# Later scheduling of the spectral-coefficient setup in the first spectrum body, with matching wait positions on PE, ACT and DVE

A Trainium2 kernel in raw Bass, reviewed for correctness before it was run.

## The reference

~~~python
import numpy as np
import jax
import jax.numpy as jnp
def _softmax(x, axis=-1):
    return jax.nn.softmax(x, axis=axis)
def _gelu(x):
    return jax.nn.gelu(x, approximate=True)
def _silu(x):
    return jax.nn.silu(x)
def _sigmoid(x):
    return jax.nn.sigmoid(x)
def _layernorm(x, axis=-1, eps=1e-05):
    m = jnp.mean(x, axis=axis, keepdims=True)
    v = jnp.var(x, axis=axis, keepdims=True)
    return (x - m) / jnp.sqrt(v + eps)
def _scatter_add(tgt, idx, src, axis=0):
    return tgt.at[idx].add(src)
def _segment_sum(src, seg, n):
    return jax.ops.segment_sum(src, seg, n)
kernel_name = 'mk_adj_preln_d2_adj_r2_2fbaab'
def setup_inputs(seed: int=0):
    np.random.seed(seed)
    _w = jnp.asarray
    def _rec_inputs():
        import jax
        import jax.numpy as jnp
        _gk = jax.random.key(seed)
        x = -0.0005207 + 1.001 * jax.random.normal(jax.random.fold_in(_gk, 1), (4096, 128), jnp.float32)
        _a = jax.random.bernoulli(jax.random.fold_in(_gk, 2), 0.00390625, (4096, 4096))
        _a = jnp.logical_or(_a, jnp.swapaxes(_a, -1, -2))
        _a = jnp.logical_or(_a, jnp.eye(4096, dtype=bool))
        _af = _a.astype(jnp.float32)
        _af = _af * jax.random.uniform(jax.random.fold_in(_gk, 3), (4096, 4096), jnp.float32, 0.05, 5.41998)
        adj = _af
        return (x, adj)
    x, adj = _rec_inputs()
    def _L0_gnn_setup():
        import jax, jax.numpy as jnp
        import numpy as np
        N = 4096
        C = 128
        key = jax.random.key(seed)
        k1, k2, k3 = jax.random.split(key, 3)
        x = jax.random.normal(k1, (N, C), dtype=jnp.float32)
        evals = jax.random.uniform(k2, (N,), dtype=jnp.float32)
        evecs = jax.random.normal(k3, (N, N), dtype=jnp.float32)
        t = jnp.ones((1,), dtype=jnp.float32)
        return {'x': x, 'evals': evals, 'evecs': evecs, 't': t}
    _L0_gnn_all = _L0_gnn_setup()
    _L0_gnn_in = {k: v for k, v in _L0_gnn_all.items() if k in ('evals', 't')}
    del _L0_gnn_all
    def _L1_gnn_setup():
        import jax, jax.numpy as jnp
        import numpy as np
        N = 4096
        D = 128
        CUTOFF = 1.0
        MU = 1.0
        SIGMA = 0.5
        def sensitivity(r, mu, sigma):
            return jnp.exp(-(1.0 / r - 1.0 / mu) ** 2 / (2.0 * sigma * sigma))
        key = jax.random.key(seed)
        k_z, k_d, k_w = jax.random.split(key, 3)
        z = jax.random.normal(k_z, (N, D), dtype=jnp.float32)
        dist_matrix = jax.random.uniform(k_d, (N, N), dtype=jnp.float32) * 2.0 + 0.05
        W = jax.random.normal(k_w, (D, D), dtype=jnp.float32)
        B = jnp.zeros((D,), dtype=jnp.float32)
        return {'z': z, 'dist_matrix': dist_matrix, 'W': W, 'B': B}
    _L1_gnn_all = _L1_gnn_setup()
    _L1_gnn_in = {k: v for k, v in _L1_gnn_all.items() if k in ('W', 'B')}
    del _L1_gnn_all
    return {'x': x, 'adj': adj, 'L0_gnn_evals': _L0_gnn_in['evals'], 'L0_gnn_t': _L0_gnn_in['t'], 'L1_gnn_W': _L1_gnn_in['W'], 'L1_gnn_B': _L1_gnn_in['B']}
def reference(x, adj, L0_gnn_evals, L0_gnn_t, L1_gnn_W, L1_gnn_B):
    import jax
    import jax.numpy as jnp
    def _L0_gnn_ref(x, evals, evecs, t):
        import jax, jax.numpy as jnp
        import numpy as np
        N = 4096
        C = 128
        t_eff = jnp.clip(t[0], 1e-08, None)
        x_spec = jnp.einsum('nk,nc->kc', evecs, x)
        coefs = jnp.exp(-evals * t_eff)[:, None]
        out = jnp.einsum('nk,kc->nc', evecs, coefs * x_spec)
        return out
    def _L1_gnn_ref(z, dist_matrix, W, B):
        import jax, jax.numpy as jnp
        import numpy as np
        N = 4096
        D = 128
        CUTOFF = 1.0
        MU = 1.0
        SIGMA = 0.5
        def sensitivity(r, mu, sigma):
            return jnp.exp(-(1.0 / r - 1.0 / mu) ** 2 / (2.0 * sigma * sigma))
        msg = z @ W + B
        sens = sensitivity(dist_matrix, MU, SIGMA)
        weights = jnp.where(dist_matrix < CUTOFF, sens, 0.0)
        return weights @ msg
    h = jnp.maximum(_layernorm(x, axis=-1), 0.0)
    x = x + _L0_gnn_ref(h, L0_gnn_evals, adj, L0_gnn_t)
    h = jnp.maximum(_layernorm(x, axis=-1), 0.0)
    x = x + _L1_gnn_ref(h, adj, L1_gnn_W, L1_gnn_B)
    return x
_drawn_inputs = setup_inputs
def setup_inputs(seed=0):
    import zlib
    import numpy as np
    out = dict(_drawn_inputs(seed))
    spreads = {'L1_gnn_B': (0.0, 0.8)}
    factors = {'L1_gnn_W': 8.0}
    for name, (base, spread) in spreads.items():
        noise = np.random.default_rng([zlib.crc32(name.encode()), seed]).standard_normal(out[name].shape)
        drawn = base * np.exp(spread * noise) if base else spread * noise
        out[name] = jnp.asarray(drawn.astype(out[name].dtype))
    for name, factor in factors.items():
        out[name] = (out[name] * factor).astype(out[name].dtype)
    return out
~~~

## The kernel before

This version passed the check below.

Parts that the change does not touch are left out, as marked.

~~~python
import concourse.bass as bass
from concourse import mybir
from contextlib import ExitStack
def adjacency_diffusion_message_kernel(nc: bass.Bass, x_in: bass.AP, adj: bass.AP, evals: bass.AP, t_in: bass.AP,
                                       w_in: bass.AP, b_in: bass.AP, out: bass.AP):
    fp32 = mybir.dt.float32
    ALU = mybir.AluOpType
    ACT = mybir.ActivationFunctionType
    P = 128
    N, C = x_in.shape
    BLOCKS = 4
    ROWS = BLOCKS * P
    TILES = 8
    COLS = TILES * P
    CHUNKS = N // ROWS
    STRIPS = N // COLS
    UNITS = CHUNKS * STRIPS
    BODY = 8
    BODIES = UNITS // BODY
    SPECTRUM, DIFFUSE, MESSAGE, DRAIN = range(4)
    N_W = {SPECTRUM: 3, DIFFUSE: 2, MESSAGE: 3}
    FIRST_W = {DIFFUSE: 0, SPECTRUM: 2, MESSAGE: 5}
    STORED = FIRST_W[MESSAGE]
    GROUPS = TILES // 2
    QUADS = 4
    B32 = 32
    R_BLOCKS = ROWS // B32
    RING = 4
    LOADS = UNITS // RING
    MSG_LAG = 4
    AHEAD = 3
    EPS = 1e-5
    T_MIN = 1e-8
    R_TINY = float(2.0 ** -30)
    SIGN_OFF = 0x7FFFFFFF
    assert FIRST_W[SPECTRUM] == N_W[DIFFUSE] == 2 and TILES * B32 * QUADS == COLS
    assert STORED == N_W[SPECTRUM] + N_W[DIFFUSE] and STORED + N_W[MESSAGE] == TILES
    TURNED = N_W[SPECTRUM]
# ... lines 39 to 43 left out
    w_dram = nc.dram_tensor("weights_t", [CHUNKS, STRIPS, P, STORED, ROWS], fp32).ap()
    ctx = ExitStack()
    with ctx:
        def sb(name, shape):
            return ctx.enter_context(nc.sbuf_tensor(name, shape, fp32))
        def sem(name):
            return ctx.enter_context(nc.semaphore(name))
# ... lines 51 to 53 left out
        MSG_COLS = 4 * B32
        BACK = STORED - 1
        E_PART = R_BLOCKS * MSG_COLS
# ... lines 57 to 64 left out
        STAGE_AT = (8, 11)
        MAG_AT = {SPECTRUM: (None, None, 14, 17), DIFFUSE: (20, 24, 26, 30), MESSAGE: (8, 11, 0, 20)}
        WEIGHT_AT = {SPECTRUM: (20, 23, 26, 29), DIFFUSE: (22, 14, 17, 28), MESSAGE: (3, 24, 14, 17)}
# ... lines 68 to 96 left out
        ps = ctx.enter_context(nc.psum_tensor("ps", [P, 8, 512], fp32))
# ... lines 98 to 258 left out
            nc.gpsimd.memset(tiny_sb[:, :], R_TINY).then_inc(eps_ready, 1)
            nc.gpsimd.memset(eps_sb[:, :], EPS).then_inc(eps_ready, 1)
            nc.gpsimd.memset(ident[:, :], 0.0).then_inc(ident_ready, 1)
            pool.wait_ge(ident_ready, 1)
            nc.gpsimd.affine_select(out=ident[:, :], in_=ident[:, :], compare_op=ALU.not_equal, fill=1.0, base=0,
                                    pattern=[[-1, P]], channel_multiplier=1).then_inc(ident_ready, 1)
        @block.scalar
        def _(act):
            def copy_unit(phase, b, first, j):
                if late(phase, first, j, 4) != SPECTRUM:
                    return
                jj = (j - 4) % BODY
                bb = b if j >= 4 else (BODIES - 1 if first else b - 1)
                if not (phase == SPECTRUM and first and j < 6):
                    act.wait_ge(w_stored[(jj - 2) % RING], 16 * (BODY // RING * bb + (jj - 2) // RING + 1))
                for t in range(TURNED):
                    act.wait_ge(turned, TURNED * (BODY * bb + jj) + t + 1)
                    nc.scalar.activation(stage(jj % 2)[:, t * ROWS:(t + 1) * ROWS], ps[:, turn_bank(jj, t), :],
                                         ACT.Copy).then_inc(copied, 1)
            def mag_unit(phase, b, first, j):
                u = BODY * b + j
                act.wait_ge(diffuse_turned, GROUPS * u + 1)
                if first and j < RING:
                    act.wait_ge(turned, TURNED * (UNITS - RING + j + 1))
                else:
                    act.wait_ge(weight_done, UNITS + u - RING + 1)
                nc.scalar.activation(mag(DIFFUSE, j % RING), from_adj(DIFFUSE)[:, j % 2],
                                     ACT.Abs).then_inc(abs_done, 1)
            def ln_unit(phase, b, first, j):
                ph = late(phase, first, j, 1)
                if ph not in (SPECTRUM, DIFFUSE, MESSAGE):
                    return
                g = count(phase, b, j) - 1
                slot = (j - 1) % RING
                if ph == SPECTRUM:
                    act.wait_ge(mag_done, g + 1)
                elif ph == DIFFUSE:
                    act.wait_ge(abs_done, g - UNITS + 1)
                else:
                    act.wait_ge(mag_done, g - UNITS + 1)
                old = late(phase, first, j, 1 + RING)
                bb = b if j >= 1 + RING else (b - 1 if not first else BODIES - 1)
                loads = BODY // RING * bb + ((j - 1 - RING) % BODY) // RING + 1
                if ph == old == SPECTRUM:
                    act.wait_ge(turned, TURNED * (g - RING + 1))
                elif ph == old == DIFFUSE:
                    act.wait_ge(w_stored[slot], 16 * (LOADS + loads))
                elif old == SPECTRUM:
                    if slot in (0, 3):
                        act.wait_ge(turned, TURNED * (UNITS - 2 if slot == 0 else UNITS))
                    else:
                        act.wait_ge(weight_done, UNITS - 2 + slot)
                elif old == DIFFUSE and slot == 0:
                    act.wait_ge(diffuse_done, GROUPS * UNITS)
                elif old == DIFFUSE and slot == 1:
                    act.wait_ge(weight_done, 2 * UNITS - 1)
                elif old == DIFFUSE:
                    act.wait_ge(w_stored[slot - 1], 16 * 2 * LOADS)
                elif old == MESSAGE:
                    act.wait_ge(message_done, g - RING - MESSAGE * UNITS + 1)
                nc.scalar.activation(weight(ph, slot), mag(ph, slot), ACT.Ln,
                                     bias=tiny_sb[:, :]).then_inc(ln_done, 1)
            def square_unit(phase, b, first, j):
                ph = late(phase, first, j, 2)
                if ph not in (SPECTRUM, DIFFUSE, MESSAGE):
                    return
                g = count(phase, b, j) - 2
                slot = (j - 2) % RING
                act.wait_ge(z_done, g + 1)
                nc.scalar.activation(weight(ph, slot), mag(ph, slot), ACT.Square).then_inc(sq_done, 1)
            def inv_unit(phase, b, first, j):
                ph = late(phase, first, j, 1)
                if ph not in (SPECTRUM, DIFFUSE, MESSAGE):
                    return
                g = count(phase, b, j) - 1
                slot = (j - 1) % RING
                act.wait_ge(ln_done, g + 1)
                nc.scalar.activation(weight(ph, slot), weight(ph, slot), ACT.Exp,
                                     scale=-1.0).then_inc(inv_done, 1)
            def exp_unit(phase, b, first, j):
                ph = late(phase, first, j, 2)
                if ph not in (SPECTRUM, DIFFUSE, MESSAGE):
                    return
                g = count(phase, b, j) - 2
                slot = (j - 2) % RING
                act.wait_ge(sq_done, g + 1)
                nc.scalar.activation(weight(ph, slot), weight(ph, slot), ACT.Exp,
                                     scale=-2.0).then_inc(exp_done, 1)
            def rstd_start(n, par):
                act.wait_ge(mv_done, n + 1)
                if not isinstance(n, int) or n >= 2:
                    act.wait_ge(rstd_done, n - 1)
                nc.scalar.activation(ln_var[:, par], mv[:, par, :, 1], ACT.Ln,
                                     bias=eps_sb[:, :]).then_inc(lnvar_done, 1)
                act.wait_ge(lnvar_done, n + 1)
                nc.scalar.activation(rstd0[:, par], ln_var[:, par], ACT.Exp, scale=-0.5).then_inc(rstd0_done, 1)
            def period(phase, b, first, j):
                if phase == SPECTRUM and first and j + 1 < CHUNKS:
                    rstd_start(j + 1, (j + 1) % 2)
                strip = ended_strip(phase, b, first)
                if strip is not None and j == 0:
                    act.wait_ge(spectrum_used, BODY * (strip + 1))
                    nc.scalar.activation(spec_t[:, :, :].rearrange("p t (q j) -> p q t j", q=QUADS),
                                         ps[:, 0:2, :].rearrange("p a (q t j) -> p (a q) t j", q=2, t=TILES),
                                         ACT.Copy).then_inc(spec_copied, 1)
                for ph, chunk, step in tails(phase, b, first, j):
                    n = chunk + (CHUNKS if ph == MESSAGE else 0)
                    if (ph, step) in ((DIFFUSE, 1), (MESSAGE, 4)):
                        par = parity(j, step)
                        if ph == DIFFUSE:
                            act.wait_ge(diffuse_done, GROUPS * STRIPS * (chunk + 1))
                        else:
                            act.wait_ge(message_done, STRIPS * (chunk + 1))
                        act.wait_ge(acc_turned, n)
                        nc.scalar.activation(acc_t[:, :], ps[:, par, :], ACT.Copy).then_inc(acc_copied, 1)
                    if (ph, step) == (DIFFUSE, 4):
                        par = parity(j, step)
                        act.wait_ge(h2_turned, chunk + 1)
                        nc.scalar.activation(
                            h2_t[:, :, :].rearrange("p t (a q j) -> p a q t j", a=2, q=2)[:, par],
                            ps[:, tail_bank(ph, par), :].rearrange("p (q t j) -> p q t j", q=2, t=TILES), ACT.Relu).then_inc(h2t_ready, 1)
                    if (ph, step) == (MESSAGE, 6):
                        act.wait_ge(out_ready, chunk + 1)
                        act.dma_start(out_chunks[chunk], x[:, chunk]).then_inc(out_stored, 16)
                copy_unit(phase, b, first, j)
                ln_unit(phase, b, first, j)
                square_unit(phase, b, first, j)
                inv_unit(phase, b, first, j)
                exp_unit(phase, b, first, j)
                if phase == DIFFUSE:
                    mag_unit(phase, b, first, j)
                for ph, chunk, step in tails(phase, b, first, j):
                    if (ph, step) == (DIFFUSE, 2):
                        rstd_start(CHUNKS + chunk, parity(j, step))
                if phase == SPECTRUM and first and j == 2:
                    act.wait_ge(ev_transposed, 1)
                    act.wait_ge(t_ready, 1)
                    nc.scalar.activation(coef[:, :], ps[:, 2, 0:N // P], ACT.Exp, scale=t_neg[:, :])\
                        .then_inc(coef_ready, 1)
            nc.scalar.preload_act_table_set("natural_log_exp_and_others")
            act.wait_ge(eps_ready, 2)
            rstd_start(0, 0)
            for k in range(STRIPS):
                act.dma_start(ev_rows[k * TILES:(k + 1) * TILES, :].rearrange("t (q j) -> t q j", q=QUADS),
                              ev_quads[k]).then_inc(small_here, 16)
            act.dma_start(t_sb[:, :], t_in.partition_broadcast(P)).then_inc(small_here, 16)
            act.dma_start(w_sb[:, :], w_in).then_inc(small_here, 16)
            act.dma_start(b_sb[:, :], b_in.partition_broadcast(P)).then_inc(small_here, 16)
            bodies(act, SPECTRUM, period)
            bodies(act, DIFFUSE, period)
            bodies(act, MESSAGE, period)
            bodies(act, DRAIN, period, 7)
            act.wait_ge(out_stored, 16 * CHUNKS)
        @block.vector
        def _(dve):
            def diffuse_turn(b, first, j, q):
                u = BODY * b + j
                if q == 0:
                    dve.wait_ge(unit_here[j % RING],
                                16 * (LOADS + QUADS * (BODY // RING * b + j // RING + 1)))
                if not (first and j < 2):
                    dve.wait_ge(diffuse_done, GROUPS * (u - 2) + q + 1)
                if q == 0 and first and j == 1:
                    dve.wait_ge(weight_done, UNITS - 2)
                if q == 0 and not (first and j < 2):
                    dve.wait_ge(z_done, UNITS + u - 1)
                src = unit_quads[:, j % RING, :, 2 * q * B32:(2 * q + 2) * B32].rearrange("p r (t i) -> p t r i", t=2)
                dst = adj_t[:, j % 2, 2 * q:2 * q + 2, :].rearrange("p t (r i) -> p t r i", i=B32)
                nc.vector.transpose(dst, src).then_inc(diffuse_turned, 1)
            def message_turn(b, first, j):
                dve.wait_ge(unit_here[j % RING],
                            16 * (LOADS + QUADS * (LOADS + BODY // RING * b + j // RING + 1)))
                if first and j < 2:
                    dve.wait_ge(diffuse_done, GROUPS * (UNITS - 1 + j))
                dve.wait_ge(z_done, 2 * UNITS + BODY * b + j - 1)
                nc.vector.transpose(
                    adj_t[:, j % 2, w_tiles(MESSAGE), :].rearrange("p t (r i) -> p t r i", i=B32),
                    unit_msg[:, j % RING, :, MSG_COLS - N_W[MESSAGE] * B32:MSG_COLS]
                    .rearrange("p r (t i) -> p t r i", i=B32)).then_inc(message_turned, 1)
            def mag_unit(phase, b, first, j):
                u = BODY * b + j
                dst = mag(phase, j % RING)
                if not (phase == SPECTRUM and first and j < RING):
                    dve.wait_ge(weight_done, count(phase, b, j) - RING + 1)
                if phase == SPECTRUM:
                    if first and j == 0:
                        for i in range(BLOCKS - 1):
                            dve.wait_ge(first_here[i], 16)
                    dve.wait_ge(unit_here[j % RING], 16 * (BODY // RING * b + j // RING + 1))
                    dst = dst.rearrange("p (t bq j) -> p t bq j", t=N_W[SPECTRUM], j=B32)
                    src = unit_tiles[:, j % RING, FIRST_W[SPECTRUM]:FIRST_W[MESSAGE]]
                else:
                    dve.wait_ge(message_turned, u + 1)
                    if first and j < 2:
                        for i in range(RING):
                            dve.wait_ge(w_stored[i], 16 * LOADS)
                    if first and j == 2:
                        dve.wait_ge(diffuse_done, GROUPS * UNITS)
                    if first and j == 3:
                        dve.wait_ge(w_stored[0], 16 * 2 * LOADS)
                    src = from_adj(phase)[:, j % 2]
                nc.vector.tensor_scalar(dst.bitcast(mybir.dt.int32), src.bitcast(mybir.dt.int32), SIGN_OFF, None,
                                        ALU.bitwise_and).then_inc(mag_done, 1)
            def z_unit(phase, b, first, j):
                ph = late(phase, first, j, 1)
                if ph not in (SPECTRUM, DIFFUSE, MESSAGE):
                    return
                g, slot = count(phase, b, j) - 1, (j - 1) % RING
                dve.wait_ge(inv_done, g + 1)
                if ph == SPECTRUM:
                    rows = [(unit_tiles[:, slot, FIRST_W[SPECTRUM] + t],
                             *(buf(ph, slot)[:, t * ROWS:(t + 1) * ROWS].rearrange("p (bq j) -> p bq j", j=B32)
                               for buf in (mag, weight))) for t in range(N_W[SPECTRUM])]
                else:
                    rows = [(from_adj(ph)[:, (j - 1) % 2], mag(ph, slot), weight(ph, slot))]
                for r, z, inv in rows:
                    last = nc.vector.scalar_tensor_tensor(out=z, in0=r, scalar=1.0, in1=inv, op0=ALU.subtract,
                                                          op1=ALU.mult)
                last.then_inc(z_done, 1)
            def mask_unit(phase, b, first, j):
                ph = late(phase, first, j, 3)
                if ph not in (SPECTRUM, DIFFUSE, MESSAGE):
                    return
                g, slot = count(phase, b, j) - 3, (j - 3) % RING
                dve.wait_ge(exp_done, g + 1)
                nc.vector.scalar_tensor_tensor(out=weight(ph, slot), in0=mag(ph, slot), scalar=0.0,
                                               in1=weight(ph, slot), op0=ALU.is_lt,
                                               op1=ALU.mult).then_inc(weight_done, 1)
            def ln_stats(n, par, rows):
                nc.vector.memset(newton[:, par, 1:2], 0.0)
                for i in range(BLOCKS):
                    last = nc.vector.bn_stats(bn[:, par, i], rows[:, i])
                last.then_inc(bn_done, 1)
                dve.wait_ge(bn_done, n + 1)
                nc.vector.memset(newton[:, par, 0:1], 0.0)
                for i in range(BLOCKS):
                    last = nc.vector.bn_aggr(mv[:, par, i], bn[:, par, i])
                last.then_inc(mv_done, 1)
            def ln_apply(n, par, rows, centred):
                dve.wait_ge(rstd0_done, n + 1)
                nc.vector.tensor_tensor(newton[:, par], rstd0[:, par], rstd0[:, par], ALU.mult).then_inc(nr1_done, 1)
                dve.wait_ge(nr1_done, n + 1)
                nc.vector.scalar_tensor_tensor(out=newton[:, par], in0=mv[:, par, :, 1], scalar=EPS,
                                               in1=newton[:, par], op0=ALU.add, op1=ALU.mult).then_inc(nr2_done, 1)
                dve.wait_ge(nr2_done, n + 1)
                nc.vector.tensor_scalar(newton[:, par], newton[:, par], -0.5, 1.5, ALU.mult, ALU.add)\
                    .then_inc(nr3_done, 1)
                dve.wait_ge(nr3_done, n + 1)
                nc.vector.tensor_tensor(rstd[:, par], newton[:, par], rstd0[:, par], ALU.mult).then_inc(rstd_done, 1)
                dve.wait_ge(rstd_done, n + 1)
                for i in range(BLOCKS):
                    last = nc.vector.tensor_scalar(centred[:, i], rows[:, i], mv[:, par, i, 0:1],
                                                   rstd[:, par, i:i + 1], ALU.subtract, ALU.mult)
                last.then_inc(centred_done, 1)
            def ln_x_stats(c):
                dve.wait_ge(x_here[c], 16)
                ln_stats(c, c % 2, x[:, c])
            def ln_x_apply(c):
                ln_apply(c, c % 2, x[:, c], h[:, c])
                dve.wait_ge(centred_done, c + 1)
                nc.vector.tensor_scalar(h[:, c], h[:, c], 0.0, None, ALU.max).then_inc(h_ready, 1)
            def period(phase, b, first, j):
                strip = ended_strip(phase, b, first)
                if strip is not None and j == 2:
                    dve.wait_ge(spec_turned, strip + 1)
                    dve.wait_ge(coef_ready, 1)
                    nc.vector.tensor_tensor(
                        s[:, bass.ds(strip * TILES, TILES), :],
                        ps[:, 2:4, :].rearrange("p a (t c) -> p (a t) c", c=C),
                        coef[:, bass.ds(strip * TILES, TILES)].unsqueeze(2).broadcast_to([P, TILES, C]),
                        ALU.mult).then_inc(s_ready, 1)
                for ph, chunk, step in tails(phase, b, first, j):
                    par = parity(j, step)
                    bank = ps[:, tail_bank(ph, par), :].rearrange("p (b c) -> p b c", c=C)
                    if (ph, step) == (DIFFUSE, 2):
                        dve.wait_ge(acc_turned, chunk + 1)
                        nc.vector.tensor_tensor(x[:, chunk], x[:, chunk], bank, ALU.add).then_inc(x1_ready, 1)
                        dve.wait_ge(x1_ready, chunk + 1)
                        ln_stats(CHUNKS + chunk, par, x[:, chunk])
                    if (ph, step) == (DIFFUSE, 3):
                        dve.wait_ge(h2_turned, chunk)
                        ln_apply(CHUNKS + chunk, par, x[:, chunk], h2)
                    if (ph, step, par) == (DIFFUSE, 5, 1):
                        k = strip_of(phase, b, first, j, step)
                        dve.wait_ge(msg_summed, k + 1)
                        nc.vector.tensor_tensor(msg[:, bass.ds(k * TILES, TILES), :],
                                                ps[:, 4:6, :].rearrange("p a (t c) -> p (a t) c", c=C),
                                                b_sb[:, :].unsqueeze(1).broadcast_to([P, TILES, C]),
                                                ALU.add).then_inc(msg_ready, 1)
                    if (ph, step) == (MESSAGE, 5):
                        dve.wait_ge(acc_turned, CHUNKS + chunk + 1)
                        nc.vector.tensor_tensor(x[:, chunk], x[:, chunk], bank, ALU.add).then_inc(out_ready, 1)
                if phase == DIFFUSE:
                    diffuse_turn(b, first, j, 0)
                    diffuse_turn(b, first, j, 1)
                    z_unit(phase, b, first, j)
                    diffuse_turn(b, first, j, 2)
                    mask_unit(phase, b, first, j)
                    diffuse_turn(b, first, j, 3)
                    return
                if phase == MESSAGE:
                    message_turn(b, first, j)
                if phase == SPECTRUM and first and j + 1 < CHUNKS:
                    ln_x_apply(j + 1)
                mask_unit(phase, b, first, j)
                if phase != DRAIN:
                    mag_unit(phase, b, first, j)
                z_unit(phase, b, first, j)
                if phase == SPECTRUM and first and j + 2 < CHUNKS:
                    ln_x_stats(j + 2)
                if phase == SPECTRUM and first and j == 1:
                    dve.wait_ge(small_here, 16 * (STRIPS + 3))
                    nc.vector.tensor_scalar(t_neg[:, :], t_sb[:, :], T_MIN, -1.0, ALU.max, ALU.mult)\
                        .then_inc(t_ready, 1)
            ln_x_stats(0)
            ln_x_apply(0)
            ln_x_stats(1)
            bodies(dve, SPECTRUM, period)
            bodies(dve, DIFFUSE, period)
            bodies(dve, MESSAGE, period)
            bodies(dve, DRAIN, period, 7)
        @block.tensor
        def _(pe):
            def turn_unit(phase, b, first, j):
                if late(phase, first, j, 4) != SPECTRUM:
                    return
                jj = (j - 4) % BODY
                bb = b if j >= 4 else (BODIES - 1 if first else b - 1)
                pe.wait_ge(weight_done, BODY * bb + jj + 1)
                for t in range(TURNED):
                    n = TURNED * (BODY * bb + jj) + t
                    if not (isinstance(n, int) and n < 4):
                        pe.wait_ge(copied, n - 3)
                    for i in range(BLOCKS):
                        at = t * ROWS + i * P
                        last = nc.tensor.transpose(ps[:, turn_bank(jj, t), i * P:(i + 1) * P],
                                                   weight(SPECTRUM, jj % RING)[:, at:at + P], ident[:, :])
                    last.then_inc(turned, 1)
            def spectrum_period(phase, b, first, j):
                if first and j == 2:
                    pe.wait_ge(ident_ready, 2)
                    pe.wait_ge(small_here, 16 * (STRIPS + 3))
                    nc.tensor.transpose(ps[:, 2, 0:N // P], ev_rows[:, :], ident[0:N // P, 0:N // P])\
                        .then_inc(ev_transposed, 1)
                if not first or j > 0:
                    pe.wait_ge(unit_here[j % RING], 16 * (BODY // RING * b + j // RING + 1))
                turn_unit(phase, b, first, j)
                if first:
                    pe.wait_ge(h_ready, j + 1)
                elif j == 0:
                    pe.wait_ge(spec_copied, b)
                for i in range(BLOCKS):
                    if first and j == 0:
                        pe.wait_ge(first_here[i] if i < BLOCKS - 1 else unit_here[0], 16)
                    for half in range(2):
                        last = nc.tensor.matmul(ps[:, half, :], h[:, j, i, :],
                                                unit_full[:, j % RING, i, half * 512:(half + 1) * 512],
                                                start=(j == 0 and i == 0), stop=(j == BODY - 1 and i == BLOCKS - 1))
                last.then_inc(spectrum_used, 1)
                strip_tail(phase, b, first, j)
            def strip_tail(phase, b, first, j):
                strip = ended_strip(phase, b, first)
                if strip is None or j != 1:
                    return
                pe.wait_ge(spec_copied, strip + 1)
                pe.wait_ge(coef_ready, 1)
                for t in range(TILES):
                    last = nc.tensor.transpose(ps[:, 2 + t // 4, (t % 4) * P:(t % 4 + 1) * P],
                                               spec_t[:, t, :], ident[:, :])
                last.then_inc(spec_turned, 1)
            def diffuse_sum(b, first, j, q):
                u = BODY * b + j
                strip = j % STRIPS
                acc = j // STRIPS
                pe.wait_ge(diffuse_turned, GROUPS * u + q + 1)
                if q == 0 and first and j == 0:
                    pe.wait_ge(spec_copied, STRIPS)
                if q == 0 and first and j < STRIPS:
                    pe.wait_ge(s_ready, strip + 1)
                if q == 0 and strip == 0 and not first:
                    pe.wait_ge(acc_copied, 2 * b + acc - 1)
                for t in range(2):
                    tile = 2 * q + t
                    last = nc.tensor.matmul(ps[:, acc, :], s[:, strip * TILES + tile, :], adj_t[:, j % 2, tile, :],
                                            start=(strip == 0 and tile == 0),
                                            stop=(strip == STRIPS - 1 and tile == TILES - 1))
                last.then_inc(diffuse_done, 1)
            def turn_acc(ph, chunk, bank):
                n = chunk + (CHUNKS if ph == MESSAGE else 0)
                pe.wait_ge(acc_copied, n + 1)
                for i in range(BLOCKS):
                    last = nc.tensor.transpose(ps[:, bank, i * P:(i + 1) * P], acc_t[:, i * P:(i + 1) * P],
                                               ident[:, :])
                last.then_inc(acc_turned, 1)
            def chunk_tails(phase, b, first, j):
                for ph, chunk, step in tails(phase, b, first, j):
                    par = parity(j, step)
                    bank = tail_bank(ph, par)
                    if (ph, step) == (DIFFUSE, 1):
                        if first and ph == phase:
                            pe.wait_ge(s_ready, STRIPS)
                        turn_acc(ph, chunk, bank)
                    if (ph, step) == (DIFFUSE, 3):
                        pe.wait_ge(centred_done, CHUNKS + chunk + 1)
                        for i in range(BLOCKS):
                            last = nc.tensor.transpose(ps[:, bank, i * P:(i + 1) * P], h2[:, i], ident[:, :])
                        last.then_inc(h2_turned, 1)
                    if (ph, step, par) == (DIFFUSE, 4, 1):
                        k = strip_of(phase, b, first, j, step)
                        pe.wait_ge(h2t_ready, chunk + 1)
                        if ph == phase and first:
                            pe.wait_ge(copied, TURNED * UNITS)
                        for t in range(TILES):
                            last = nc.tensor.matmul(ps[:, 4 + t // 4, (t % 4) * P:(t % 4 + 1) * P],
                                                    h2_t[:, t, :],
                                                    w_sb[:, :], start=True, stop=True)
                        last.then_inc(msg_summed, 1)
                    if (ph, step) == (MESSAGE, 4):
                        turn_acc(ph, chunk, bank)
            def diffuse_period(phase, b, first, j):
                turn_unit(phase, b, first, j)
                for q in range(GROUPS):
                    diffuse_sum(b, first, j, q)
                    if q == 1:
                        strip_tail(phase, b, first, j)
                        chunk_tails(phase, b, first, j)
            def stored_sum(bb, jj):
                strip, acc, slot = jj % STRIPS, jj // STRIPS, jj % RING
                start = isinstance(bb, int) and bb == 0
                if strip == 0:
                    pe.wait_ge(acc_copied, CHUNKS - 1 if start and acc == 0 else CHUNKS)
                if start and acc == 0:
                    pe.wait_ge(msg_ready, strip + 1)
                pe.wait_ge(w_here[slot], 32 * (BODY // RING * bb + jj // RING + 1))
                for t in range(STORED):
                    nc.tensor.matmul(ps[:, acc, :], msg[:, strip * TILES + t, :],
                                     w_back[:, slot, t, :] if t < BACK else w_back_last(slot),
                                     start=(strip == 0 and t == 0), stop=False)
            def message_sum(phase, b, first, j):
                if phase == MESSAGE and first and j < AHEAD:
                    stored_sum(0, j)
                if late(phase, first, j, MSG_LAG) != MESSAGE:
                    return
                g = count(phase, b, j) - MSG_LAG
                jj = (j - MSG_LAG) % BODY
                bb = b if j >= MSG_LAG else (BODIES - 1 if first else b - 1)
                strip, acc, slot = jj % STRIPS, jj // STRIPS, jj % RING
                if not (phase == MESSAGE and first and jj < AHEAD):
                    stored_sum(bb, jj)
                pe.wait_ge(weight_done, g + 1)
                for t in range(STORED, TILES):
                    last = nc.tensor.matmul(ps[:, acc, :], msg[:, strip * TILES + t, :],
                                            weight(MESSAGE, slot)[:, (t - STORED) * ROWS:(t - STORED + 1) * ROWS],
                                            start=False, stop=(strip == STRIPS - 1 and t == TILES - 1))
                last.then_inc(message_done, 1)
            def message_period(phase, b, first, j):
                message_sum(phase, b, first, j)
                chunk_tails(phase, b, first, j)
            def drain_period(phase, b, first, j):
                message_sum(phase, b, first, j)
                chunk_tails(phase, b, first, j)
            bodies(pe, SPECTRUM, spectrum_period)
            bodies(pe, DIFFUSE, diffuse_period)
            bodies(pe, MESSAGE, message_period)
            bodies(pe, DRAIN, drain_period, 7)
_INS = ["x", "adj", "L0_gnn_evals", "L0_gnn_t", "L1_gnn_W", "L1_gnn_B"]
def kernel(**inputs):
    import numpy as _np
    import concourse.bacc as _bacc
    from concourse import mybir as _mybir
    from concourse.bass_utils import run_bass_kernel_spmd as _run
    nc = _bacc.Bacc("TRN2", target_bir_lowering=False, num_devices=1)
    arrays, args = {}, []
    for name in _INS:
        a = _np.ascontiguousarray(inputs[name])
        arrays[f"in_{name}_dram"] = a
        args.append(nc.dram_tensor(f"in_{name}_dram", a.shape, _mybir.dt.from_np(a.dtype), kind="ExternalInput").ap())
    rows, cols = arrays["in_x_dram"].shape
    out = nc.dram_tensor("out_dram", (rows, cols), _mybir.dt.float32, kind="ExternalOutput").ap()
# ... lines 738 to 741 left out
~~~

## The change

The eigenvalue transpose, the scaled time `t_neg` and the `Exp` that fills `coef` are needed only when the first strip ends, so they need not sit in the crowded opening units. The change moves the DVE step from unit 1 to unit 4, and the PE and ACT steps from unit 2 to unit 5, of the first spectrum body. The small input DMAs get more time to land and the layernorm pipeline starts with less in its way. One start-up wait on `diffuse_done` in the message phase moves to unit 5 as well.

~~~diff
--- before.py
+++ after.py
@@ -389,9 +389,9 @@
                     mag_unit(phase, b, first, j)
                 for ph, chunk, step in tails(phase, b, first, j):
                     if (ph, step) == (DIFFUSE, 2):
                         rstd_start(CHUNKS + chunk, parity(j, step))
-                if phase == SPECTRUM and first and j == 2:
+                if phase == SPECTRUM and first and j == 5:
                     act.wait_ge(ev_transposed, 1)
                     act.wait_ge(t_ready, 1)
                     nc.scalar.activation(coef[:, :], ps[:, 2, 0:N // P], ACT.Exp, scale=t_neg[:, :])\
                         .then_inc(coef_ready, 1)
@@ -451,9 +451,9 @@
                     dve.wait_ge(message_turned, u + 1)
                     if first and j < 2:
                         for i in range(RING):
                             dve.wait_ge(w_stored[i], 16 * LOADS)
-                    if first and j == 2:
+                    if first and j == 5:
                         dve.wait_ge(diffuse_done, GROUPS * UNITS)
                     if first and j == 3:
                         dve.wait_ge(w_stored[0], 16 * 2 * LOADS)
                     src = from_adj(phase)[:, j % 2]
@@ -565,9 +565,9 @@
                     mag_unit(phase, b, first, j)
                 z_unit(phase, b, first, j)
                 if phase == SPECTRUM and first and j + 2 < CHUNKS:
                     ln_x_stats(j + 2)
-                if phase == SPECTRUM and first and j == 1:
+                if phase == SPECTRUM and first and j == 4:
                     dve.wait_ge(small_here, 16 * (STRIPS + 3))
                     nc.vector.tensor_scalar(t_neg[:, :], t_sb[:, :], T_MIN, -1.0, ALU.max, ALU.mult)\
                         .then_inc(t_ready, 1)
             ln_x_stats(0)
@@ -594,9 +594,9 @@
                         last = nc.tensor.transpose(ps[:, turn_bank(jj, t), i * P:(i + 1) * P],
                                                    weight(SPECTRUM, jj % RING)[:, at:at + P], ident[:, :])
                     last.then_inc(turned, 1)
             def spectrum_period(phase, b, first, j):
-                if first and j == 2:
+                if first and j == 5:
                     pe.wait_ge(ident_ready, 2)
                     pe.wait_ge(small_here, 16 * (STRIPS + 3))
                     nc.tensor.transpose(ps[:, 2, 0:N // P], ev_rows[:, :], ident[0:N // P, 0:N // P])\
                         .then_inc(ev_transposed, 1)
~~~

## The check

The check is the build for the chip, then a run in the instruction-level simulator with its race detector on. The run must end, and the outputs must be finite and agree with the reference within bounds. The ways it can end:

A. it passes
B. a data race: two accesses to the same memory (SBUF, PSUM or DRAM) that nothing orders, a PSUM bank conflict among them
C. a semaphore race: a wait that different increments can meet, or an increment or clear that is not ordered with a wait and can change what the wait sees
D. deadlock or hang: instructions wait on each other for ever, whether the build finds the cycle, the simulator stops, or the run times out
E. NaN or inf turns up in an output or on the way
F. wrong values: finite, but they differ from the reference by more than the check allows
G. a read of memory that was never written or still holds another tile's data, or an access out of bounds
H. the build refuses the kernel: no space, an operand or instruction that the hardware rules do not allow, or a check of the builder such as low-precision accumulation
I. the chip stops the program with an error

## The review, before the run

**Constants.** CHUNKS = 8, STRIPS = 4, UNITS = 32, BODY = 8, BODIES = 4, GROUPS = 4, TURNED = 3.

**Coefficient chain, no cycle.**
- DVE issues `t_neg` at the end of unit 4, after `small_here` reaches 16·7. The seven DMAs are four for `ev_quads` and one each for t, W and B.
- PE transposes `ev_rows` at the head of unit 5. ACT evaluates `coef` at the end of its unit 5, after `ev_transposed` and `t_ready`.
- ACT's earlier unit-5 work waits on `turned`, which PE raises after its transpose. DVE's `z_unit` waits on `inv_done`, which ACT raises before it blocks on `ev_transposed`.
- The first steps that depend on the `coef` step being finished are `strip_tail` at j = 1 and the DVE multiply at j = 2 of the next body. Both wait on `coef_ready`.

**PSUM bank 2.** The transpose writes `ps[:, 2, 0:32]`. Spectrum sums use banks 0 and 1. The next writer of bank 2 is `strip_tail`, behind `pe.wait_ge(coef_ready, 1)`, so ACT's read is finished. `turn_bank` is not shown. The four-deep `copied, n - 3` throttle, and the `copied` wait before the message matmuls write banks 4 and 5, suggest banks 4–7. Safe.

**`small_here` data.** `w_sb` and `b_sb` are first read in DIFFUSE, well after the moved waits on both engines. Safe.

**Message-phase wait.** `dve.wait_ge(diffuse_done, GROUPS * UNITS)` moves from j = 2 to j = 5. At j = 2, `mag(MESSAGE, 2)` goes to offset 0, apparently memory that the diffusion matmuls read. `message_turn` runs before `mag_unit` in every message unit and waits for `GROUPS * (UNITS - 1 + j)` when `first and j < 2`. At j = 1 that is 4·32 = 128, the same value. DVE has therefore met the full count before unit 2, and the moved wait was redundant. Safe.

**`ident`, the doubtful place.** Pool writes it with `memset` and then `affine_select`, each raising `ident_ready`. The only consumer wait in the shown code is PE's `pe.wait_ge(ident_ready, 2)`, inside the block that moved. Besides ordering the eigenvalue transpose, that wait covered every later PE read of `ident`.

The first such reads do not come at unit 5. `spectrum_period` calls `turn_unit` every unit, and `late(phase, first, j, 4)` becomes SPECTRUM at j = 4. There jj = 0, and PE issues three groups of four `nc.tensor.transpose(..., ident[:, :])`. In the old order the wait at j = 2 preceded them. Now they run one unit before it.

Other paths that might order the two:
- `weight_done >= 1` comes from DVE, fed by ACT, which waited on `eps_ready >= 2`. Pool raises `eps_ready` at the two earlier memsets, before it touches `ident`.
- `unit_here` counts adjacency loads and `h_ready` is raised by DVE. Neither depends on the identity.
- For n < 4 there is no `copied` wait, and `copied` comes from ACT in any case.
- `affine_select` is the last instruction shown in the Pool block, so no later Pool increment can carry its completion.

Nothing orders Pool's two writes of `ident` before PE's reads at j = 4. In time Pool finishes long before, so the values would probably be right. The happens-before edge is still missing, and a race detector should report Pool's write against PE's read. The Trainium skill's architecture overview says engines run independently and synchronize only through semaphores, so elapsed time is not an ordering.

**Numerics.** The arithmetic is unchanged.

**Least trust.** The `turn_unit` call at j = 4 of the first spectrum body, reading `ident` ahead of `ident_ready`.

A 7%, B 86%, C 2%, D 2%, E 0.5%, F 1%, G 1%, H 0.5%, I 0%.

Forecast: B

## The result

The version failed with a data race.

~~~text
RaceCondition: Single-core race (core 0)
READ(ident) without proper synchronization with prior op WRITE(ident) which is Pool instruction #9, but this READ is only synchronized with Pool instructions through #6.
Prior Instruction I-1035 :  PL TensorScalarAffineSelect out=[dt.float32@ident_set:[[128, 128], [1, 128]]] in=[R[Pool_val_1065353216_1036], dt.float32@ident_set:[[128, 128], [1, 128]]] base=0 pattern=[[-1, 128]] channel_multiplier=1 compare_op=AluOpType.not_equal fill_value=nan  update:S[ident_ready]++1
Current Instruction I-3352 :  PE Matmult wait:S[weight_done]>=1 out=[dt.float32@ps_set+2048:[[4096, 128], [1, 128]]] in=[dt.float32@ident_set:[[128, 128], [1, 128]], dt.float32@work_set+10240:[[16384, 128], [1, 128]]] start_tensor_calc=True stop_tensor_calc=True is_transpose=True tile_size=(128, 128) tile_position=(0, 0) 
~~~

## The repair

A later version passed the same check. Against the failing version:

~~~diff
--- before.py
+++ after.py
@@ -446,19 +446,19 @@
                             dve.wait_ge(first_here[i], 16)
                     dve.wait_ge(unit_here[j % RING], 16 * (BODY // RING * b + j // RING + 1))
                     dst = dst.rearrange("p (t bq j) -> p t bq j", t=N_W[SPECTRUM], j=B32)
                     src = unit_tiles[:, j % RING, FIRST_W[SPECTRUM]:FIRST_W[MESSAGE]]
                 else:
                     dve.wait_ge(message_turned, u + 1)
                     if first and j < 2:
                         for i in range(RING):
                             dve.wait_ge(w_stored[i], 16 * LOADS)
-                    if first and j == 5:
+                    if first and j == 2:
                         dve.wait_ge(diffuse_done, GROUPS * UNITS)
                     if first and j == 3:
                         dve.wait_ge(w_stored[0], 16 * 2 * LOADS)
                     src = from_adj(phase)[:, j % 2]
                 nc.vector.tensor_scalar(dst.bitcast(mybir.dt.int32), src.bitcast(mybir.dt.int32), SIGN_OFF, None,
                                         ALU.bitwise_and).then_inc(mag_done, 1)
             def z_unit(phase, b, first, j):
                 ph = late(phase, first, j, 1)
                 if ph not in (SPECTRUM, DIFFUSE, MESSAGE):
@@ -589,20 +589,21 @@
                     n = TURNED * (BODY * bb + jj) + t
                     if not (isinstance(n, int) and n < 4):
                         pe.wait_ge(copied, n - 3)
                     for i in range(BLOCKS):
                         at = t * ROWS + i * P
                         last = nc.tensor.transpose(ps[:, turn_bank(jj, t), i * P:(i + 1) * P],
                                                    weight(SPECTRUM, jj % RING)[:, at:at + P], ident[:, :])
                     last.then_inc(turned, 1)
             def spectrum_period(phase, b, first, j):
+                if first and j == 4:
+                    pe.wait_ge(ident_ready, 2)
                 if first and j == 5:
-                    pe.wait_ge(ident_ready, 2)
                     pe.wait_ge(small_here, 16 * (STRIPS + 3))
                     nc.tensor.transpose(ps[:, 2, 0:N // P], ev_rows[:, :], ident[0:N // P, 0:N // P])\
                         .then_inc(ev_transposed, 1)
                 if not first or j > 0:
                     pe.wait_ge(unit_here[j % RING], 16 * (BODY // RING * b + j // RING + 1))
                 turn_unit(phase, b, first, j)
                 if first:
                     pe.wait_ge(h_ready, j + 1)
                 elif j == 0:
~~~

## Which parts matter

Each of these was run through the same check:

- only the part of the repair at lines 455 to 455 (from `if first and j == 5:`) of the failing version: failed with a data race, as before
- only the part of the repair at lines 598 to 599 (from `if first and j == 5:`) of the failing version: passed the check

## Why

**The fault.** Pool writes `ident` twice, with a `memset` and an `affine_select`, and each raises `ident_ready`. Apart from Pool's own `pool.wait_ge(ident_ready, 1)` between the two writes, the only wait on that semaphore in the printed code is PE's `pe.wait_ge(ident_ready, 2)`. The change moved the block that holds it from `if first and j == 2:` to `if first and j == 5:`.

That wait served two purposes. It ordered the eigenvalue transpose beside it, and because PE keeps program order it also covered every later PE read of `ident`. `turn_unit` has no `ident_ready` wait of its own and relied on the second purpose.

**The arithmetic.** `spectrum_period` calls `turn_unit` in every unit, and `turn_unit` returns early until `late(phase, first, j, 4)` is SPECTRUM. In the first body that happens at j = 4. There jj = (4 − 4) % 8 = 0 and bb = 0, so the wait is `weight_done >= BODY * 0 + 0 + 1 = 1`. The tool shows the reading instruction as a PE `Matmult` with `is_transpose=True`, `wait:S[weight_done]>=1` and `ident_set` among its inputs. That value belongs to unit j = 4 of the first body, one unit before the moved wait.

**What PE had learned by then.** `weight_done` is raised by DVE in `mask_unit`, which waits on `exp_done` from ACT. ACT began with `act.wait_ge(eps_ready, 2)`, and Pool raises `eps_ready` at its two memsets of `tiny_sb` and `eps_sb`, before it writes `ident`. PE therefore holds an ordering with Pool up to those memsets and no further. This agrees with "only synchronized with Pool instructions through #6" against the `affine_select` as #9. For t = 0 to 2 of jj = 0, n is below 4, so there is no `copied` wait either.

**The repair.** The hunk at lines 598 to 599 adds `if first and j == 4:` with `pe.wait_ge(ident_ready, 2)` at the head of `spectrum_period`, and removes the wait from the j == 5 block. The wait now precedes the first `turn_unit` that transposes, and so every PE read of `ident`. The run with only this hunk passed. It is a cure: it restores a real semaphore edge from Pool's last write to PE's first read. Pool's writes wait for nothing that PE does in the printed code, so no cycle arises.

**What has nothing to do with it.** The hunk at line 455 puts the DVE wait `dve.wait_ge(diffuse_done, GROUPS * UNITS)` back at j == 2. Alone it failed with the same race, and the version that keeps that wait at j == 5 passed once the `ident_ready` hunk was in. The code says why: `message_turn` at j = 1 already waits for `GROUPS * (UNITS - 1 + 1)` = 4 · 32 = 128, which is the full count. The moves of the `t_neg` and `coef` steps stay in the repaired version and do no harm.

**Not settled.** Pool's numbering is not printed, so matching #6 to the `eps_sb` memset is an inference. The output values of the failing version are not shown, since the detector stopped the run first.

## On a chip

The missing order is real on a chip too: the Trainium skill's architecture overview says engines run in parallel and synchronize only through semaphores. Harm would need Pool's few instructions on `ident` to be still unfinished when PE reaches its fifth unit; the transposes could then use a partial or not yet written identity and store wrong weights, silently. By the code that delay looks unlikely, and no run on a chip is shown.

## The review in hindsight

The forecast was right, with the right cause. The deciding step was to ask what else the moved wait had covered: "Besides ordering the eigenvalue transpose, that wait covered every later PE read of `ident`." The review then located the first such read by evaluating the four-unit lag in `turn_unit`, which gives j = 4 against a wait now at j = 5.

It also tested the other possible paths. It traced `weight_done` back through DVE and ACT to `eps_ready` and found that this stops before Pool touches `ident`, which is the gap the tool reports as #6 against #9.

Its claim that the moved `diffuse_done` wait was redundant also holds: the partial repair that leaves that wait at j == 5 passed. No real flaw shows.

## What to carry to other kernels

When a wait moves later in one engine's program, list every instruction of that engine that it used to precede, not only those in its own block. A single wait on a constant written once at start-up often covers all later readers by program order. For work that lags by some units, compute the first trip that really runs and compare it with the trip of the wait. Another semaphore helps only if the increment waited for is itself ordered after the completion of the write in question, directly or through other engines; an increment from before that write proves nothing about it.
